# Cross-attention scores: a semaphore per half and a new interleaving of score and max matmuls on the tensor engine

A Trainium2 kernel in raw Bass, reviewed for correctness before it was run.

## The reference

~~~python
import numpy as np
import jax
import jax.numpy as jnp
def _softmax(x, axis=-1):
    return jax.nn.softmax(x, axis=axis)
def _gelu(x):
    return jax.nn.gelu(x, approximate=True)
def _silu(x):
    return jax.nn.silu(x)
def _sigmoid(x):
    return jax.nn.sigmoid(x)
def _layernorm(x, axis=-1, eps=1e-05):
    m = jnp.mean(x, axis=axis, keepdims=True)
    v = jnp.var(x, axis=axis, keepdims=True)
    return (x - m) / jnp.sqrt(v + eps)
def _scatter_add(tgt, idx, src, axis=0):
    return tgt.at[idx].add(src)
def _segment_sum(src, seg, n):
    return jax.ops.segment_sum(src, seg, n)
kernel_name = 'mk_decoder_postln_d1_seqx_r4_b3bbca'
def setup_inputs(seed: int=0):
    np.random.seed(seed)
    _w = jnp.asarray
    def _rec_inputs():
        import jax
        import jax.numpy as jnp
        _rk = jax.random.key(seed)
        x = 7.22e-05 + 1 * jax.random.normal(jax.random.fold_in(_rk, 1), (32, 128, 512), jnp.float32)
        _lenS = 128 - jax.random.randint(jax.random.fold_in(_rk, 7), (32,), 0, max(1, 128 // 4) + 1, jnp.int32)
        _lenS2 = 128 - jax.random.randint(jax.random.fold_in(_rk, 8), (32,), 0, max(1, 128 // 4) + 1, jnp.int32)
        _ctx_2048P = jax.random.normal(jax.random.fold_in(_rk, 11), (32, 16, 512), jnp.float32)
        _ctx_2048c = jax.random.dirichlet(jax.random.fold_in(_rk, 511), 0.3 * jnp.ones((16,), jnp.float32), (32, 128))
        _ctx_2048t = jnp.einsum('bsk,bkd->bsd', _ctx_2048c, _ctx_2048P)
        _ctx_2048t = _ctx_2048t * jax.lax.rsqrt(jnp.mean(jnp.square(_ctx_2048t)) + 1e-12) * 0.953939
        ctx_2048 = 4.13588e-05 + 0.999923 * (_ctx_2048t + 0.3 * jax.random.normal(jax.random.fold_in(_rk, 611), (32, 128, 512), jnp.float32))
        return (x, ctx_2048)
    x, ctx_2048 = _rec_inputs()
    def _L0_attn_setup():
        import jax, jax.numpy as jnp
        import numpy as np
        D_MODEL = 512
        N_HEADS = 16
        HEAD_DIM = D_MODEL // N_HEADS
        ROPE_THETA = 10000.0
        BATCH = 2
        SEQ_LEN = 512
        def _apply_rope(x):
            S = x.shape[2]
            inv_freq = 1.0 / ROPE_THETA ** (jnp.arange(0, HEAD_DIM, 2, dtype=jnp.float32) / HEAD_DIM)
            t = jnp.arange(S, dtype=jnp.float32)
            freqs = jnp.outer(t, inv_freq)
            cos = jnp.cos(freqs)
            sin = jnp.sin(freqs)
            x1 = x[..., 0::2]
            x2 = x[..., 1::2]
            rot = jnp.stack([x1 * cos - x2 * sin, x1 * sin + x2 * cos], axis=-1)
            return rot.reshape(x.shape)
        key = jax.random.key(seed)
        ks = jax.random.split(key, 5)
        scale = 1.0 / np.sqrt(D_MODEL)
        x = jax.random.normal(ks[0], (BATCH, SEQ_LEN, D_MODEL), dtype=jnp.float32)
        Wq = jax.random.normal(ks[1], (D_MODEL, D_MODEL), dtype=jnp.float32) * scale
        Wk = jax.random.normal(ks[2], (D_MODEL, D_MODEL), dtype=jnp.float32) * scale
        Wv = jax.random.normal(ks[3], (D_MODEL, D_MODEL), dtype=jnp.float32) * scale
        Wo = jax.random.normal(ks[4], (D_MODEL, D_MODEL), dtype=jnp.float32) * scale
        return {'x': x, 'Wq': Wq, 'Wk': Wk, 'Wv': Wv, 'Wo': Wo}
    _L0_attn_all = _L0_attn_setup()
    _L0_attn_in = {k: v for k, v in _L0_attn_all.items() if k in ('Wq', 'Wk', 'Wv', 'Wo')}
    del _L0_attn_all
    def _L0_xattn_setup():
        import jax, jax.numpy as jnp
        import numpy as np
        N_HEAD = 8
        key = jax.random.key(seed)
        k1, k2, k3 = jax.random.split(key, 3)
        B, D, L = (4, 256, 512)
        q = jax.random.normal(k1, (B, D, L), dtype=jnp.float32)
        k = jax.random.normal(k2, (B, D, L), dtype=jnp.float32)
        v = jax.random.normal(k3, (B, D, L), dtype=jnp.float32)
        gamma = jnp.ones((), dtype=jnp.float32)
        return {'q': q, 'k': k, 'v': v, 'gamma': gamma}
    _L0_xattn_all = _L0_xattn_setup()
    _L0_xattn_in = {k: v for k, v in _L0_xattn_all.items() if k in ('gamma',)}
    del _L0_xattn_all
    def _L0_ffn_setup():
        import jax, jax.numpy as jnp
        import numpy as np
        EPS = 1e-05
        def rms_norm(x):
            return x * jax.lax.rsqrt(jnp.mean(x * x, axis=-1, keepdims=True) + EPS)
        def act_quant(x):
            scale = 127.0 / jnp.clip(jnp.max(jnp.abs(x), axis=-1, keepdims=True), 1e-05)
            q = jnp.clip(jnp.round(x * scale), -128.0, 127.0) / scale
            return x + jax.lax.stop_gradient(q - x)
        def weight_quant(w):
            scale = 1.0 / jnp.clip(jnp.mean(jnp.abs(w)), 1e-05)
            q = jnp.clip(jnp.round(w * scale), -1.0, 1.0) / scale
            return w + jax.lax.stop_gradient(q - w)
        def bitlinear158(x, w, b):
            xq = act_quant(rms_norm(x))
            wq = weight_quant(w)
            return jnp.einsum('bsd,od->bso', xq, wq) + b
        def layer_norm(x, g, b):
            mu = jnp.mean(x, axis=-1, keepdims=True)
            var = jnp.mean((x - mu) ** 2, axis=-1, keepdims=True)
            return (x - mu) * jax.lax.rsqrt(var + EPS) * g + b
        key = jax.random.key(seed)
        ks = jax.random.split(key, 3)
        d, inner = (512, 2048)
        x = jax.random.normal(ks[0], (4, 512, d), dtype=jnp.float32)
        w1 = jax.random.normal(ks[1], (inner, d), dtype=jnp.float32) * 0.02
        b1 = jnp.zeros((inner,), jnp.float32)
        ln_g = jnp.ones((inner,), jnp.float32)
        ln_b = jnp.zeros((inner,), jnp.float32)
        w2 = jax.random.normal(ks[2], (d, inner), dtype=jnp.float32) * 0.02
        b2 = jnp.zeros((d,), jnp.float32)
        return {'x': x, 'w1': w1, 'b1': b1, 'ln_g': ln_g, 'ln_b': ln_b, 'w2': w2, 'b2': b2}
    _L0_ffn_all = _L0_ffn_setup()
    _L0_ffn_in = {k: v for k, v in _L0_ffn_all.items() if k in ('w1', 'b1', 'ln_g', 'ln_b', 'w2', 'b2')}
    del _L0_ffn_all
    return {'x': x, 'ctx_2048': ctx_2048, 'L0_attn_Wq': _L0_attn_in['Wq'], 'L0_attn_Wk': _L0_attn_in['Wk'], 'L0_attn_Wv': _L0_attn_in['Wv'], 'L0_attn_Wo': _L0_attn_in['Wo'], 'L0_xattn_gamma': _L0_xattn_in['gamma'], 'L0_ffn_w1': _L0_ffn_in['w1'], 'L0_ffn_b1': _L0_ffn_in['b1'], 'L0_ffn_ln_g': _L0_ffn_in['ln_g'], 'L0_ffn_ln_b': _L0_ffn_in['ln_b'], 'L0_ffn_w2': _L0_ffn_in['w2'], 'L0_ffn_b2': _L0_ffn_in['b2']}
def reference(x, ctx_2048, L0_attn_Wq, L0_attn_Wk, L0_attn_Wv, L0_attn_Wo, L0_xattn_gamma, L0_ffn_w1, L0_ffn_b1, L0_ffn_ln_g, L0_ffn_ln_b, L0_ffn_w2, L0_ffn_b2):
    import jax
    import jax.numpy as jnp
    def _L0_attn_ref(x, Wq, Wk, Wv, Wo):
        import jax, jax.numpy as jnp
        import numpy as np
        D_MODEL = 512
        N_HEADS = 16
        HEAD_DIM = D_MODEL // N_HEADS
        ROPE_THETA = 10000.0
        BATCH = 2
        SEQ_LEN = 512
        def _apply_rope(x):
            S = x.shape[2]
            inv_freq = 1.0 / ROPE_THETA ** (jnp.arange(0, HEAD_DIM, 2, dtype=jnp.float32) / HEAD_DIM)
            t = jnp.arange(S, dtype=jnp.float32)
            freqs = jnp.outer(t, inv_freq)
            cos = jnp.cos(freqs)
            sin = jnp.sin(freqs)
            x1 = x[..., 0::2]
            x2 = x[..., 1::2]
            rot = jnp.stack([x1 * cos - x2 * sin, x1 * sin + x2 * cos], axis=-1)
            return rot.reshape(x.shape)
        B, S, _ = x.shape
        q = (x @ Wq.T).reshape(B, S, N_HEADS, HEAD_DIM).transpose(0, 2, 1, 3)
        k = (x @ Wk.T).reshape(B, S, N_HEADS, HEAD_DIM).transpose(0, 2, 1, 3)
        v = (x @ Wv.T).reshape(B, S, N_HEADS, HEAD_DIM).transpose(0, 2, 1, 3)
        q = _apply_rope(q)
        k = _apply_rope(k)
        scores = jnp.einsum('bhqd,bhkd->bhqk', q, k) / np.sqrt(HEAD_DIM).astype(np.float32)
        causal = jnp.tril(jnp.ones((S, S), dtype=bool))
        scores = jnp.where(causal, scores, -jnp.inf)
        attn = jax.nn.softmax(scores, axis=-1)
        out = jnp.einsum('bhqk,bhkd->bhqd', attn, v)
        out = out.transpose(0, 2, 1, 3).reshape(B, S, N_HEADS * HEAD_DIM)
        return out @ Wo.T
    def _L0_xattn_ref(q, k, v, gamma):
        import jax, jax.numpy as jnp
        import numpy as np
        N_HEAD = 8
        B, Dq, Lq = q.shape
        Dv, Lk = (v.shape[-2], v.shape[-1])
        h = N_HEAD
        dq = Dq // h
        dv = Dv // h
        qh = q.reshape(B, h, dq, Lq)
        kh = k.reshape(B, h, dq, Lk)
        vh = v.reshape(B, h, dv, Lk)
        scale = 1.0 / jnp.sqrt(jnp.asarray(dq, dtype=q.dtype))
        qk = jnp.einsum('bhdq,bhdl->bhql', qh, kh) * scale
        sm = jax.nn.softmax(qk, axis=-1)
        ret = jnp.einsum('bhql,bhdl->bhdq', sm, vh)
        ret = ret.reshape(B, Dv, Lq)
        return gamma * ret
    def _L0_ffn_ref(x, w1, b1, ln_g, ln_b, w2, b2):
        import jax, jax.numpy as jnp
        import numpy as np
        EPS = 1e-05
        def rms_norm(x):
            return x * jax.lax.rsqrt(jnp.mean(x * x, axis=-1, keepdims=True) + EPS)
        def act_quant(x):
            scale = 127.0 / jnp.clip(jnp.max(jnp.abs(x), axis=-1, keepdims=True), 1e-05)
            q = jnp.clip(jnp.round(x * scale), -128.0, 127.0) / scale
            return x + jax.lax.stop_gradient(q - x)
        def weight_quant(w):
            scale = 1.0 / jnp.clip(jnp.mean(jnp.abs(w)), 1e-05)
            q = jnp.clip(jnp.round(w * scale), -1.0, 1.0) / scale
            return w + jax.lax.stop_gradient(q - w)
        def bitlinear158(x, w, b):
            xq = act_quant(rms_norm(x))
            wq = weight_quant(w)
            return jnp.einsum('bsd,od->bso', xq, wq) + b
        def layer_norm(x, g, b):
            mu = jnp.mean(x, axis=-1, keepdims=True)
            var = jnp.mean((x - mu) ** 2, axis=-1, keepdims=True)
            return (x - mu) * jax.lax.rsqrt(var + EPS) * g + b
        h = jax.nn.silu(bitlinear158(x, w1, b1))
        h = jax.nn.gelu(h, approximate=False)
        h = layer_norm(h, ln_g, ln_b)
        return bitlinear158(h, w2, b2)
    x = _layernorm(x + _L0_attn_ref(x, L0_attn_Wq, L0_attn_Wk, L0_attn_Wv, L0_attn_Wo), axis=-1)
    x = _layernorm(x + _L0_xattn_ref(x, ctx_2048, ctx_2048, L0_xattn_gamma), axis=-1)
    x = _layernorm(x + _L0_ffn_ref(x, L0_ffn_w1, L0_ffn_b1, L0_ffn_ln_g, L0_ffn_ln_b, L0_ffn_w2, L0_ffn_b2), axis=-1)
    return x
_drawn_inputs = setup_inputs
def setup_inputs(seed=0):
    import zlib
    import numpy as np
    out = dict(_drawn_inputs(seed))
    spreads = {'L0_ffn_b1': (0.0, 0.1),
     'L0_ffn_ln_g': (1.0, 0.2),
     'L0_ffn_ln_b': (0.0, 0.1),
     'L0_ffn_b2': (0.0, 0.1)}
    factors = {}
    for name, (base, spread) in spreads.items():
        noise = np.random.default_rng([zlib.crc32(name.encode()), seed]).standard_normal(out[name].shape)
        drawn = base * np.exp(spread * noise) if base else spread * noise
        out[name] = jnp.asarray(drawn.astype(out[name].dtype))
    for name, factor in factors.items():
        out[name] = (out[name] * factor).astype(out[name].dtype)
    return out
~~~

## The kernel before

This version passed the check below.

Parts that the change does not touch are left out, as marked.

~~~python
from contextlib import ExitStack
import concourse.bass as bass
import numpy as np
from concourse import mybir
F32 = mybir.dt.float32
F32R = mybir.dt.float32r
BF16 = mybir.dt.bfloat16
ALU = mybir.AluOpType
ACT = mybir.ActivationFunctionType
AX = mybir.AxisListType
P = 128
S = 128
D = 512
KC = D // P
NH = 16
DH = D // NH
HPC = P // DH
XH = 8
XD = S // XH
F = 2048
FC = F // P
EPS = 1e-5
MASKED = -1e30
PARTS = 2
X_BANDS = ((0, 0, 1), (1, 0, 2))
C_BANDS = ((0, 0, 2), (2, 0, 1))
STACK = 3 * XD
ROWS = STACK + PARTS
HALF = P // 2
ROUND = 12582912.0
def rows(ap, b, n=P):
    return ap[bass.ds(b * n, n), :]
def later(b):
    return not (isinstance(b, int) and b == 0)
def pipeline(eng, NB, depth, step, also=None):
    for t in range(depth + 1):
# ... lines 37 to 39 left out
    with eng.Fori(depth + 1, NB) as t:
        step(t, lambda k: True)
    for t in range(NB, NB + depth):
        step(t, lambda k: t - k < NB)
def self_attention(nc, NB, t_in, scratch):
    with ExitStack() as ctx:
        def sb(name, shape, dt=F32):
            return ctx.enter_context(nc.sbuf_tensor("a_" + name, shape, dt))
        def sem(name):
            return ctx.enter_context(nc.semaphore("a_" + name))
# ... lines 50 to 89 left out
        bank = [ctx.enter_context(nc.psum_tensor(f"a_bank{i}", [P, D], F32)) for i in range(8)]
# ... lines 91 to 110 left out
        trT_done = sem("trT_done")
        score_done = sem("score_done")
        smax_done = sem("smax_done")
        sub_done = sem("sub_done")
        exp_done = sem("exp_done")
        pT_done = sem("pT_done")
        pT_act = sem("pT_act")
# ... lines 118 to 133 left out
        CONSTS = 4 + HPC
        block = ctx.enter_context(nc.Block())
        @block.sync
        def _(sp):
# ... lines 138 to 180 left out
            with sp.Fori(4, NB) as t:
                step(t, lambda k: True)
            for t in range(NB, NB + 3):
                step(t, lambda k: t - k < NB)
# ... lines 185 to 249 left out
        def _(act):
# ... lines 251 to 267 left out
            def k_transposed(b):
                act.wait_ge(tr_done, 2 * b + 1)
                if later(b):
                    act.wait_ge(score_done, 4 * b)
                for j in range(HPC):
                    lo, hi = DH * j, DH * (j + 1)
# ... lines 274 to 276 left out
            def q_transposed(b):
                act.wait_ge(tr_done, 2 * b + 2)
                if later(b):
                    act.wait_ge(score_done, 4 * b)
                act.activation(qT[:, :, :], q_ps[:, :].rearrange("p (c n) -> p c n", c=KC),
                               ACT.Copy).then_inc(trT_done, 1)
            def exponentials(b, g):
                act.wait_ge(sub_done, 4 * b + 2 * g + 2)
                act.activation(prob[:, 8 * g:8 * g + 8, :], prob[:, 8 * g:8 * g + 8, :], ACT.Exp,
                               scale=float(1.0 / np.sqrt(np.float32(DH)))).then_inc(exp_done, 1)
            def prob_transposed(b, g):
                act.wait_ge(pT_done, 4 * b + g + 1)
# ... lines 289 to 315 left out
        def _(dve):
# ... lines 317 to 342 left out
            def maxima(b, g):
                dve.wait_ge(score_done, 4 * b + g + 1)
                dve.tensor_reduce(smax[:, 4 * g:4 * g + 4], bank[g][:, :].rearrange("p (h n) -> p h n", h=4), AX.X,
                                  ALU.max).then_inc(smax_done, 1)
            def shift(b, g):
                dve.wait_ge(smax_done, 4 * b + g + 1)
# ... lines 349 to 421 left out
        def _(pe):
# ... lines 423 to 429 left out
            def project(b, n):
                ps = (q_ps, k_ps, v_ps)[n]
                if n == 1:
                    pe.wait_ge(xT_split, b + 1)
                if not later(b):
                    pe.wait_ge(w_lo_done, (2, 1, 3)[n])
                if n < 2 and later(b):
# ... lines 437 to 449 left out
            def scores(b, c):
# ... lines 451 to 459 left out
                pe.matmul(bank[c][:, :], qT[:, c, :], kT[:, c, :, :].rearrange("p j n -> p (j n)"),
                          start=True, stop=False)
                pe.matmul(bank[c][:, :], ident_b[:, :], mask4[:, :, :].rearrange("p j n -> p (j n)"),
                          start=False, stop=True).then_inc(score_done, 1)
            def transpose_out(b):
                pe.wait_ge(o_done, 2 * b + 2)
# ... lines 466 to 469 left out
            def out_projection(b):
# ... lines 471 to 474 left out
                else:
                    pe.wait_ge(v_done, b + 2)
                if not later(b):
                    pe.wait_ge(w_lo_done, 4)
                triple(v_ps[:, :], oT_hi, oT_lo, wo_hi, wo_lo).then_inc(out_done, 1)
            def transpose_prob(b, g):
                pe.wait_ge(exp_done, 2 * b + g // 2 + 1)
                for h in range(4 * g, 4 * g + 4):
                    last = pe.transpose(bank[g][:, (h % 4) * P:(h % 4 + 1) * P], prob[:, h, :], ident[:, :])
                last.then_inc(pT_done, 1)
            def attend(b, g):
# ... lines 486 to 493 left out
                for h in range(8):
                    last = pe.matmul(av[:, h * (DH + 1):(h + 1) * (DH + 1)], probT[:, 8 * g + h, :],
                                     v1[:, 8 * g + h, :], start=True, stop=True)
                last.then_inc(av_done, 1)
            def step(t, on):
                if on(2):
                    transpose_prob(t - 2, 3)
                    attend(t - 2, 0)
                    attend(t - 2, 1)
                if on(1):
                    transpose(t - 1, q_rot, q_ps, q_rope, 4 * (t - 1) + 4)
                if on(0):
                    project(t, 1)
                if on(1):
                    scores(t - 1, 0)
                if on(2):
                    transpose_out(t - 2)
                if on(1):
                    scores(t - 1, 1)
                    scores(t - 1, 2)
                if on(0):
                    project(t, 0)
                if on(1):
                    scores(t - 1, 3)
                if on(2):
                    out_projection(t - 2)
                if on(0):
                    transpose(t, k_rot, k_ps, k_rope, 4 * t + 5)
                if on(1):
                    transpose_prob(t - 1, 0)
                    transpose_prob(t - 1, 1)
                if on(0):
                    project(t, 2)
                if on(1):
                    transpose_prob(t - 1, 2)
            pe.wait_ge(const_ld, 16 * CONSTS)
            pipeline(pe, NB, 2, step)
def cross_attention(nc, NB, t_in, scratch, ffn_stage, ffn_abs):
    XG = XH // 2
    PAIRS = XH * KC // 2
    UNITS = XH * KC
    STEPS = XH
    def half(e, n=ROWS):
        return slice(HALF * e, HALF * e + n)
    def bank_of(k):
        return k % 3
    with ExitStack() as ctx:
        def sb(name, shape, dt=F32):
            return ctx.enter_context(nc.sbuf_tensor("b_" + name, shape, dt))
        def sem(name):
            return ctx.enter_context(nc.semaphore("b_" + name))
        xs = [[sb(f"xs{p}{g}", [P, 2, D], F32R) for g in range(2)] for p in range(2)]
        cs = [[sb(f"cs{p}{g}", [P, 2, D], F32R) for g in range(2)] for p in range(2)]
        ident = sb("ident", [P, P])
        cT_in = sb("cT_in", [P, KC, S])
        vT = [sb(f"vT{p}", [P, KC, XH, 2 * XD]) for p in range(2)]
        prob = [sb(f"prob{i}", [P, D]) for i in range(8)]
        smax = [sb(f"smax{g}", [P, 2, 2, KC]) for g in range(2)]
        neg_max = [sb(f"neg_max{g}", [XG * KC, P]) for g in range(2)]
        max_part = [sb(f"max_part{g}", [XG * KC, PARTS, P], F32R) for g in range(2)]
        heads = [sb(f"heads{g}", [P, D]) for g in range(2)]
        den = sb("den", [P, XH * D // P])
        rcp = sb("rcp", [P, XH * D // P])
        gamma = sb("gamma", [P, 1])
        rden = sb("rden", [P, XH * D // P])
        m_ps = [ctx.enter_context(nc.psum_tensor(f"b_m{i}", [P, 2, D], F32)) for i in range(2)]
        e_ps = [ctx.enter_context(nc.psum_tensor(f"b_e{i}", [P, D], F32)) for i in range(3)]
        av_ps = ctx.enter_context(nc.psum_tensor("b_av", [P, D], F32))
        const_ld = sem("const_ld")
        ones_done = sem("ones_done")
        stack_ld = [[sem(f"stack_ld{p}{g}") for g in range(2)] for p in range(2)]
        cT_ld = sem("cT_ld")
        vT_done = sem("vT_done")
        score_done = sem("score_done")
        exp_done = sem("exp_done")
        max_score = sem("max_score")
        max_done = sem("max_done")
        mt_done = sem("mt_done")
        neg_done = sem("neg_done")
        part_done = sem("part_done")
        max_ld = [[sem(f"max_ld{p}{g}") for g in range(2)] for p in range(2)]
        av_done = sem("av_done")
        heads_done = sem("heads_done")
        heads_st = [sem(f"heads_st{g}") for g in range(2)]
        den_ld = sem("den_ld")
        rden_done = sem("rden_done")
        rden_st = sem("rden_st")
        pool_passed = sem("pool_passed")
        ffn_ld = [sem(f"ffn_ld{m}") for m in range(2)]
        ffn_sums = sem("ffn_sums")
        STACK_LOADS = 2 * (len(X_BANDS) + len(C_BANDS))
        MAX_LOADS = 2 * PARTS
        block = ctx.enter_context(nc.Block())
        def after(s, p):
            return s + p, 1 - p
        def before(s, p):
            return (s + p - 1, 1 - p)
        def pairs(eng, pair):
            pair(0, True, False)
            if NB > 4:
                with eng.Fori(1, NB // 2 - 1) as s:
                    pair(s, False, False)
            pair(NB // 2 - 1, False, True)
        @block.sync
        def _(sp):
            def load_stacks(s, p, g):
                b = 2 * s + p
                def part_rows(src, e, part, n):
                    rows_of = src[bass.ds(b * (PARTS * P) + part * P, n * P), :].rearrange(
                        "(r h) q -> r h q", h=XH)
                    return rows_of[:, XG * g + 2 * e:XG * g + 2 * e + 2, :]
                for e in range(2):
                    for band, part, n in X_BANDS:
                        at = HALF * e + XD * band
                        sp.dma_start(xs[p][g][at:at + n * XD, :, :].bitcast(F32),
                                     part_rows(scratch["x_part"], e, part, n)).then_inc(stack_ld[p][g], 16)
                    for band, part, n in C_BANDS:
                        at = HALF * e + XD * band
                        sp.dma_start(cs[p][g][at:at + n * XD, :, :].bitcast(F32),
                                     part_rows(scratch["c_part"], e, part, n)).then_inc(stack_ld[p][g], 16)
            def load_cT(b):
                sp.dma_start(cT_in[:, :, :].rearrange("p c n -> p (c n)"), rows(t_in["ctxT"], b)).then_inc(cT_ld, 16)
            def store_heads(b, g):
                sp.wait_ge(heads_done, 2 * b + g + 1)
                sp.dma_start(scratch["heads"][bass.ds(b * (2 * P) + g * P, P), :], heads[g][:, :]).then_inc(
                    heads_st[g], 16)
            def load_den(b):
                for g in range(2):
                    sp.wait_ge(heads_st[g], 16 * b + 16)
                    src = scratch["heads"][bass.ds(b * (2 * P) + g * P, P), :].rearrange(
                        "(h r) q -> h r q", r=2 * XD)[:, XD, :]
                    sp.dma_start(den[64 * g:64 * (g + 1), :], src).then_inc(den_ld, 16)
            def store_rden(b):
                sp.wait_ge(rden_done, 2 * b + 3)
                sp.dma_start(scratch["rden"][bass.ds(b * P, P), :], rden[:, :]).then_inc(rden_st, 16)
            sp.wait_ge(ones_done, 2)
            load_stacks(0, 0, 0)
            sp.dma_start(ident[:, :], t_in["ident"]).then_inc(const_ld, 16)
            sp.dma_start(gamma[:, :], t_in["gamma"].partition_broadcast(P)).then_inc(const_ld, 16)
            sp.wait_ge(ones_done, 4)
            load_stacks(0, 0, 1)
            load_cT(0)
            for g in range(2):
                sp.wait_ge(ones_done, 6 + 2 * g)
                load_stacks(0, 1, g)
            def load_weights(m, c):
                cols = slice(c * F, (c + 1) * F)
                sp.dma_start(ffn_stage[m][:, cols], t_in[("w1T", "w2T")[m]][:, cols]).then_inc(ffn_ld[m], 16)
            def step(s, p, first, last, load, weights=((), ())):
                t = 2 * s + p
                if not last:
                    sp.wait_ge(vT_done, t + 1)
                    load_cT(t + 1)
                if not first:
                    store_heads(t - 1, 1)
                    load_den(t - 1)
                if load:
                    sp.wait_ge(score_done, PAIRS * t + PAIRS // 2)
                    load_stacks(s + 1, p, 0)
                for m, c in weights[0]:
                    load_weights(m, c)
                if not first:
                    store_rden(t - 1)
                store_heads(t, 0)
                if load:
                    sp.wait_ge(score_done, PAIRS * t + PAIRS)
                    load_stacks(s + 1, p, 1)
                for m, c in weights[1]:
                    load_weights(m, c)
            def pair(s, first, last):
                weights = [((), ()), ((), ())]
                if first:
                    weights = [(((0, 0),), ((0, 1),)), (((0, 2),), ((0, 3),))]
                if last:
                    weights[0] = (((1, 0), (1, 1)), ((1, 2), (1, 3)))
                step(s, 0, first, False, not last, weights[0])
                step(s, 1, False, last, not last, weights[1])
            pairs(sp, pair)
            store_heads(NB - 1, 1)
            load_den(NB - 1)
            store_rden(NB - 1)
            for g in range(2):
                sp.wait_ge(heads_st[g], 16 * NB)
            sp.wait_ge(rden_st, 16 * NB)
        @block.gpsimd
        def _(pool):
            n = 0
            for c in (cs[0][0], cs[0][1], cs[1][0], cs[1][1]):
                for e in range(2):
                    pool.memset(c[HALF * e + 32:HALF * (e + 1), :, :].bitcast(F32), 1.0).then_inc(ones_done, 1)
                    n += 1
                    pool.wait_ge(ones_done, n)
            for v in vT:
                pool.memset(v[:, :, :, XD:2 * XD], 1.0).then_inc(ones_done, 1)
                n += 1
                pool.wait_ge(ones_done, n)
            def values(s, p, first=False):
                b = 2 * s + p
                pool.wait_ge(cT_ld, 16 * b + 16)
                if not first:
                    pool.wait_ge(av_done, STEPS * (b - 1))
                pool.sem_inc(pool_passed, 1)
                pool.tensor_scalar(vT[p][:, :, :, 0:XD], cT_in[:, :, :].rearrange("p c (h d) -> p c h d", h=XH),
                                   1.0, 0.0, ALU.mult, ALU.add).then_inc(vT_done, 1)
            def store_max(s, p, g, first=False):
                at = 4 * (2 * s + p) + 2 * g
                pool.wait_ge(neg_done, 2 * (2 * s + p) + g + 1)
                if not first:
                    s_before, p_before = before(s, p)
                    pool.wait_ge(max_ld[p_before][g], 16 * MAX_LOADS * s_before + 16 * MAX_LOADS)
                pool.sem_inc(pool_passed, 1)
                pool.tensor_scalar(max_part[g][:, 0, :], neg_max[g][:, :], 1.0, 0.0, ALU.mult, ALU.add).then_inc(
                    part_done, 1)
                pool.wait_ge(part_done, at + 1)
                pool.tensor_tensor(max_part[g][:, 1, :], neg_max[g][:, :], max_part[g][:, 0, :].bitcast(F32),
                                   ALU.subtract).then_inc(part_done, 1)
                pool.wait_ge(part_done, at + 2)
                pool.sem_inc(pool_passed, 1)
                for e in range(2):
                    for j in range(PARTS):
                        row = HALF * e + STACK + j
                        pool.dma_start(xs[p][g][row:row + 1, :, :].rearrange("r h q -> r (h q)").bitcast(F32),
                                       max_part[g][2 * KC * e:2 * KC * (e + 1), j, :].bitcast(F32)).then_inc(max_ld[p][g], 16)
            values(0, 0, first=True)
            store_max(0, 0, 0, first=True)
            def step(s, p, first, last):
                store_max(s, p, 1, first=first)
                if not last:
                    values(*after(s, p), first=first)
                    store_max(*after(s, p), 0)
            def pair(s, first, last):
                step(s, 0, first, False)
                step(s, 1, False, last)
            pairs(pool, pair)
        @block.scalar
        def _(act):
            def copy_heads(b, g, first=False):
                act.wait_ge(av_done, STEPS * b + KC * (g + 1))
                if not first:
                    act.wait_ge(heads_st[g], 16 * b)
                act.activation(heads[g][:, :], av_ps[:, :], ACT.Copy).then_inc(heads_done, 1)
            def evict_max(b, g, first=False):
                act.wait_ge(mt_done, 2 * b + g + 1)
                if not first:
                    act.wait_ge(part_done, 4 * b + 2 * g - 2)
                act.activation(neg_max[g][:, :], m_ps[0][0:XG * KC, 0, 0:P], ACT.Copy).then_inc(neg_done, 1)
            def step(t, first, second=False, last=False):
                for n in range(STEPS):
                    for j in range(XG):
                        k = XG * n + j
                        if j % 2 == 0:
                            act.wait_ge(score_done, PAIRS * t + k // 2 + 1)
                        if j == 0 and not (first and n < 2):
                            act.wait_ge(av_done, STEPS * t + n - 1)
                        act.activation(prob[k % 8][:, :], e_ps[bank_of(k)][:, :], ACT.Exp, scale=0.25).then_inc(
                            exp_done, 1)
                    if n == 0:
                        evict_max(t, 1, first=first)
                    if n == 4 and not last:
                        evict_max(t + 1, 0)
                    if n == 0 and not first:
                        copy_heads(t - 1, 1, first=second)
                    if n == 4:
                        copy_heads(t, 0, first=first)
            def pair(s, first, last):
                step(2 * s, first)
                step(2 * s + 1, False, second=first, last=last)
            evict_max(0, 0, first=True)
            pairs(act, pair)
            copy_heads(NB - 1, 1)
        @block.vector
        def _(dve):
            def pair_max(b, u):
                slot, qc = divmod(u, KC)
                g, j = divmod(slot, 2)
                dve.wait_ge(max_score, PAIRS * b + u + 1)
                dve.tensor_reduce(smax[g][:, :, j, qc], m_ps[u % 2][:, :, :], AX.X, ALU.max,
                                  negate=True).then_inc(max_done, 1)
            def reciprocals(b, first=False):
                dve.wait_ge(den_ld, 32 * b + 32)
                dve.reciprocal(rcp[:, :], den[:, :]).then_inc(rden_done, 1)
                dve.wait_ge(rden_done, 2 * b + 2)
                if not first:
                    dve.wait_ge(rden_st, 16 * b)
                dve.tensor_scalar(rden[:, :], rcp[:, :], gamma[:, 0:1], None, ALU.mult).then_inc(rden_done, 1)
            dve.memset(rcp[:, :], 0.0).then_inc(rden_done, 1)
            dve.wait_ge(rden_done, 1)
            for u in range(PAIRS):
                pair_max(0, u)
            dve.wait_ge(const_ld, 32)
            def step(s, p, first, second, last):
                t = 2 * s + p
                for n in range(STEPS):
                    if not last:
                        for j in range(2):
                            pair_max(t + 1, 2 * n + j)
                    if n == 5 and not first:
                        reciprocals(t - 1, first=second)
                    if last and n in (0, STEPS - 1):
                        m = min(n, 1)
                        dve.wait_ge(ffn_ld[m], 16 * KC)
                        for c in range(KC):
                            dve.tensor_reduce(ffn_abs[:, m, c:c + 1], ffn_stage[m][:, c * F:(c + 1) * F], AX.X,
                                              ALU.add, apply_absolute_value=True).then_inc(ffn_sums, 1)
            def pair(s, first, last):
                step(s, 0, first, False, False)
                step(s, 1, False, first, last)
            pairs(dve, pair)
            reciprocals(NB - 1)
            dve.wait_ge(ffn_sums, 2 * KC)
        @block.tensor
        def _(pe):
            def max_unit(s, p, u, first=False, after_mt=None):
                b = 2 * s + p
                slot, qc = divmod(u, KC)
                g, j = divmod(slot, 2)
                if u % (PAIRS // 2) == 0:
                    pe.wait_ge(stack_ld[p][g], 16 * STACK_LOADS * s + 16 * STACK_LOADS)
                if not (first and u < 2):
                    pe.wait_ge(max_done, PAIRS * b + u - 1)
                if after_mt is not None:
                    pe.wait_ge(neg_done, after_mt)
                for e in range(2):
                    last = pe.matmul(m_ps[u % 2][:, e, :], xs[p][g][half(e, STACK), j, qc * P:(qc + 1) * P],
                                     cs[p][g][half(e, STACK), j, :], start=True, stop=True)
                last.then_inc(max_score, 1)
            def transpose_max(s, p, g, beside):
                pe.wait_ge(max_done, beside)
                pe.transpose(m_ps[0][0:XG * KC, 0, 0:P], smax[g][:, :, :, :].rearrange("p e b c -> p (e b c)"),
                             ident[:, :]).then_inc(mt_done, 1)
            def products(s, p, n, first=False):
                b = 2 * s + p
                g, lc = divmod(n, KC)
                pe.wait_ge(exp_done, UNITS * b + XG * n + XG)
                if n == 0:
                    pe.wait_ge(vT_done, b + 1)
                if lc == 0 and not (first and g == 0):
                    pe.wait_ge(heads_done, 2 * b + g)
                for h in range(XG):
                    e, j = divmod(h, 2)
                    last = pe.matmul(av_ps[2 * XD * h:2 * XD * (h + 1), :], vT[p][:, lc, XG * g + h, :],
                                     prob[(XG * n + 2 * j + e) % 8][:, :], start=(lc == 0), stop=(lc == KC - 1))
                last.then_inc(av_done, 1)
            def score_unit(s, p, u, first):
                t = 2 * s + p
                n, j = divmod(u, 2)
                g, lc = divmod(n, KC)
                if u % (PAIRS // 2) == 0:
                    pe.wait_ge(max_ld[p][g], 16 * MAX_LOADS * s + 16 * MAX_LOADS)
                if u >= 1:
                    pe.wait_ge(exp_done, UNITS * t + 2 * u - 1)
                elif not first:
                    pe.wait_ge(exp_done, UNITS * t)
                for e in range(2):
                    last = pe.matmul(e_ps[bank_of(2 * u + e)][:, :], cs[p][g][half(e), j, lc * P:(lc + 1) * P],
                                     xs[p][g][half(e), j, :], start=True, stop=True)
                last.then_inc(score_done, 1)
            def step(s, p, first, second, last):
                t = 2 * s + p
                for n in range(STEPS):
                    score_unit(s, p, 2 * n, first)
                    if not last:
                        for u in (2 * n, 2 * n + 1):
                            after_mt = {2: 2 * t + 2, 10: 2 * t + 3}.get(u)
                            max_unit(*after(s, p), u, after_mt=after_mt)
                    score_unit(s, p, 2 * n + 1, first)
                    if n:
                        products(s, p, n - 1, first=first)
                    elif not first:
                        products(*before(s, p), STEPS - 1)
                    if n == 0:
                        transpose_max(s, p, 1, PAIRS * (t + 1) + (0 if last else 1))
                    if n == 4 and not last:
                        transpose_max(*after(s, p), 0, PAIRS * (t + 1) + 9)
            def pair(s, first, last):
                step(s, 0, first, False, False)
                step(s, 1, False, first, last)
            pe.wait_ge(ones_done, 10)
            pe.wait_ge(const_ld, 32)
            for u in range(PAIRS):
                max_unit(0, 0, u, first=True, after_mt=1 if u == 10 else None)
                if u == 9:
                    transpose_max(0, 0, 0, 9)
            pairs(pe, pair)
            products(NB // 2 - 1, 1, STEPS - 1)
def feed_forward(nc, NB, t_in, scratch, stage, w_abs, out):
    N1 = F // D
    B1_ROWS = 3
    LAG = 4
    with ExitStack() as ctx:
        def sb(name, shape, dt=F32):
            return ctx.enter_context(nc.sbuf_tensor("c_" + name, shape, dt))
        def sem(name):
            return ctx.enter_context(nc.semaphore("c_" + name))
        w1 = sb("w1", [P, KC, F], BF16)
        w2 = sb("w2", [P, FC, D], BF16)
        w_sum = sb("w_sum", [P, 2])
        w_mean = sb("w_mean", [P, 2])
        w_scale = sb("w_scale", [P, 2])
        ones = sb("ones", [P, P])
        ident = sb("ident", [P, P])
        ident_b = sb("ident_b", [P, P], BF16)
        b1_in = sb("b1_in", [1, F])
        b1_lo = sb("b1_lo", [1, F], F32R)
        b1_rows = sb("b1_rows", [B1_ROWS, F], F32R)
        ln_g = sb("ln_g", [P, F])
        ln_b = sb("ln_b", [P, F])
        b2 = sb("b2", [P, D])
        neg_half = sb("neg_half", [P, 1])
        magic = sb("magic", [P, 1])
        head = sb("head", [P, D])
        rden = sb("rden", [P, D])
        x1 = sb("x1", [P, D])
        x2_head = sb("x2_head", [P, D])
        x2_sum = sb("x2_sum", [P, D])
        x2 = sb("x2", [P, D])
        up_bn = sb("up_bn", [P, 6])
        up_mv = sb("up_mv", [P, 2])
        up_var = sb("up_var", [P, 1])
        up_rstd = sb("up_rstd", [P, 1])
        up_max = sb("up_max", [P, 1])
        up_ratio = sb("up_ratio", [P, 1])
        up_ms = sb("up_ms", [P, 1])
        up_rms = sb("up_rms", [P, 1])
        up_top = sb("up_top", [P, 1])
        up_inv = sb("up_inv", [P, 1])
        up_q = sb("up_q", [P, 1])
        up_dq = sb("up_dq", [P, LAG])
        up_dq_move = sb("up_dq_move", [P, LAG])
        up_undq = sb("up_undq", [P, 1])
        up_undq_part = sb("up_undq_part", [P, B1_ROWS], F32R)
        undqT = sb("undqT", [B1_ROWS, P], F32R)
        xq_f = sb("xq_f", [P, D])
        xq = sb("xq", [P, D], BF16)
        xqT = sb("xqT", [P, KC, P], BF16)
        h_act = sb("h_act", [P, F])
        square = sb("square", [P, F])
        mid_sum = sb("mid_sum", [P, 1])
        mid_neg = sb("mid_neg", [P, 1])
# ... lines 933 to 954 left out
        h_ps = ctx.enter_context(nc.psum_tensor("c_h", [P, N1, D], F32))
        xqT_ps = ctx.enter_context(nc.psum_tensor("c_xqT_ps", [P, D], F32))
        hqT_ps = [ctx.enter_context(nc.psum_tensor(f"c_hqT_ps{i}", [P, 2 * D], BF16)) for i in range(2)]
        y_ps = ctx.enter_context(nc.psum_tensor("c_y_ps", [P, D], F32))
# ... lines 959 to 1021 left out
        CONSTS = 3
        VECTORS = 3
# ... lines 1024 to 1062 left out
        def _(pool):
# ... lines 1064 to 1113 left out
            def undo_scale(b):
# ... lines 1115 to 1125 left out
                pool.tensor_tensor(up_undq_part[:, 2:3], up_undq[:, :], up_undq_part[:, 0:1].bitcast(F32),
                                   ALU.subtract).then_inc(undq_done, 1)
            def take_scale(b, new=True):
                if new:
                    pool.wait_ge(up_scales, 4 * b + 4)
# ... lines 1131 to 1135 left out
            def move_scale(b):
                pool.wait_ge(dq_taken, b + 1)
                if not isinstance(b, int) or b >= LAG - 1:
                    pool.wait_ge(silu_done, b - LAG + 2)
                pool.sem_inc(pool_passed, 1)
# ... lines 1141 to 1170 left out
            def step(t, on):
# ... lines 1172 to 1191 left out
                if on(2):
                    take_scale(t - 2)
                elif drained(t, 2):
                    take_scale(t - 2, new=False)
                if on(5):
                    mid_variance(t - 5)
                if on(2):
                    move_scale(t - 2)
                elif drained(t, 2):
                    move_scale(t - 2)
                if on(5):
# ... lines 1203 to 1283 left out
        def _(dve):
            def mean(m):
                dve.tensor_reduce(w_sum[:, m:m + 1], w_abs[:, m, :], AX.X, ALU.add).then_inc(w_red, 1)
                dve.wait_ge(w_tot, m + 1)
                dve.tensor_scalar(w_mean[:, m:m + 1], y_ps[:, m:m + 1], 1.0 / (D * F), EPS, ALU.mult,
                                  ALU.max).then_inc(w_red, 1)
                dve.wait_ge(w_red, 3 * m + 2)
                dve.reciprocal(w_scale[:, m:m + 1], w_mean[:, m:m + 1]).then_inc(w_red, 1)
            def clip(m, c):
                part = stage[m][:, c * F:(c + 1) * F]
                dve.wait_ge(w_scaled, KC * m + c + 1)
                dve.tensor_scalar(part, part, ROUND - 1.0, ROUND + 1.0, ALU.max, ALU.min).then_inc(w_clipped, 1)
            def x2_stats(b):
                if later(b):
# ... lines 1298 to 1326 left out
            def x2_max(b):
                if later(b):
                    dve.wait_ge(up_scales, 4 * b - 3)
                dve.wait_ge(x2_done, b + 1)
                dve.tensor_reduce(up_max[:, :], x2[:, :], AX.X, ALU.max, apply_absolute_value=True).then_inc(
                    up_max_done, 1)
            def offset(b):
# ... lines 1334 to 1337 left out
            def x2_scales(b):
# ... lines 1339 to 1342 left out
                if later(b):
                    dve.wait_ge(undq_done, 3 * b)
                    dve.wait_ge(dq_taken, b)
                dve.tensor_scalar(up_top[:, :], up_max[:, :], up_rms[:, 0:1], 1e-5, ALU.mult, ALU.max).then_inc(
                    up_scales, 1)
                dve.wait_ge(up_scales, 4 * b + 1)
# ... lines 1349 to 1354 left out
            def h_max(b):
                if later(b):
                    dve.wait_ge(dn_scales, 3 * b - 2)
                dve.wait_ge(h_ln_done, b + 1)
                dve.tensor_reduce(dn_max[:, :], h_ln[:, :], AX.X, ALU.max, apply_absolute_value=True).then_inc(
                    dn_max_done, 1)
            def down(b):
# ... lines 1362 to 1385 left out
            def h_scales(b):
                dve.wait_ge(dn_max_done, b + 1)
                dve.wait_ge(dn_rms_done, b + 1)
                if later(b):
                    dve.wait_ge(rounded, b)
                    dve.wait_ge(dn_dq_done, b)
                dve.tensor_scalar(dn_top[:, :], dn_max[:, :], dn_rms[:, 0:1], 1e-5, ALU.mult, ALU.max).then_inc(
                    dn_scales, 1)
                dve.wait_ge(dn_scales, 3 * b + 1)
# ... lines 1395 to 1459 left out
        def _(pe):
            pe.wait_ge(const_ld, 16 * CONSTS)
            for m in range(2):
                pe.wait_ge(w_red, 3 * m + 1)
                pe.matmul(y_ps[:, m:m + 1], ones[:, :], w_sum[:, m:m + 1], start=True, stop=True).then_inc(w_tot, 1)
            def transpose_h(b, g):
                pe.wait_ge(hq_done, b + 1)
# ... lines 1467 to 1481 left out
            def multiply_up(b):
                pe.wait_ge(xqT_done, 2 * b + 2)
                if not later(b):
                    pe.wait_ge(w_done, KC)
                    pe.wait_ge(b1_rows_ld, 32)
                else:
                    pe.wait_ge(silu_done, b)
                for n in range(N1):
                    pe.matmul(h_ps[:, n, :], undqT[:, :], b1_rows[:, n * D:(n + 1) * D], start=True, stop=False)
                for n in range(N1):
                    for c in range(KC):
# ... lines 1493 to 1514 left out
def decoder_layer(nc, NB, t_in, out):
    def dram(name, shape, dt=F32):
        return nc.dram_tensor(name, shape, dt, kind="Internal").ap()
# ... lines 1518 to 1525 left out
    with ExitStack() as ctx:
        stage = [ctx.enter_context(nc.sbuf_tensor(f"stage{m}", [P, KC * F], F32)) for m in range(2)]
        w_abs = ctx.enter_context(nc.sbuf_tensor("w_abs", [P, 2, KC], F32))
# ... lines 1529 to 1545 left out
def kernel(**inputs):
# ... lines 1547 to 1550 left out
    NB = x.shape[0]
# ... lines 1552 to 1566 left out
    t_in = {k[3:]: nc.dram_tensor(k, v.shape, mybir.dt.from_np(v.dtype), kind="ExternalInput").ap()
# ... lines 1568 to 1570 left out
    out = nc.dram_tensor("out_0", (NB * P, D), F32, kind="ExternalOutput").ap()
# ... lines 1572 to 1575 left out
~~~

## The change

The change lets each half of a score pair be published and consumed by itself. `score_done` becomes two semaphores, one per half `e`, so the scalar engine can start the exponential of one score bank without waiting for its partner. On the tensor engine the second score unit of every step is split, and its two halves are placed after the first and second `max_unit`. Each half then waits only for the exponential that frees its own bank, so the scalar engine should see a more even supply of scores.

~~~diff
--- before.py
+++ after.py
@@ -563,9 +563,9 @@
         ones_done = sem("ones_done")
         stack_ld = [[sem(f"stack_ld{p}{g}") for g in range(2)] for p in range(2)]
         cT_ld = sem("cT_ld")
         vT_done = sem("vT_done")
-        score_done = sem("score_done")
+        score_done = [sem(f"score_done{e}") for e in range(2)]
         exp_done = sem("exp_done")
         max_score = sem("max_score")
         max_done = sem("max_done")
         mt_done = sem("mt_done")
@@ -647,17 +647,19 @@
                 if not first:
                     store_heads(t - 1, 1)
                     load_den(t - 1)
                 if load:
-                    sp.wait_ge(score_done, PAIRS * t + PAIRS // 2)
+                    for e in range(2):
+                        sp.wait_ge(score_done[e], PAIRS * t + PAIRS // 2)
                     load_stacks(s + 1, p, 0)
                 for m, c in weights[0]:
                     load_weights(m, c)
                 if not first:
                     store_rden(t - 1)
                 store_heads(t, 0)
                 if load:
-                    sp.wait_ge(score_done, PAIRS * t + PAIRS)
+                    for e in range(2):
+                        sp.wait_ge(score_done[e], PAIRS * t + PAIRS)
                     load_stacks(s + 1, p, 1)
                 for m, c in weights[1]:
                     load_weights(m, c)
             def pair(s, first, last):
@@ -740,10 +742,9 @@
             def step(t, first, second=False, last=False):
                 for n in range(STEPS):
                     for j in range(XG):
                         k = XG * n + j
-                        if j % 2 == 0:
-                            act.wait_ge(score_done, PAIRS * t + k // 2 + 1)
+                        act.wait_ge(score_done[k % 2], PAIRS * t + k // 2 + 1)
                         if j == 0 and not (first and n < 2):
                             act.wait_ge(av_done, STEPS * t + n - 1)
                         act.activation(prob[k % 8][:, :], e_ps[bank_of(k)][:, :], ACT.Exp, scale=0.25).then_inc(
                             exp_done, 1)
@@ -833,31 +834,29 @@
                     e, j = divmod(h, 2)
                     last = pe.matmul(av_ps[2 * XD * h:2 * XD * (h + 1), :], vT[p][:, lc, XG * g + h, :],
                                      prob[(XG * n + 2 * j + e) % 8][:, :], start=(lc == 0), stop=(lc == KC - 1))
                 last.then_inc(av_done, 1)
-            def score_unit(s, p, u, first):
+            def score(s, p, u, halves, first):
                 t = 2 * s + p
                 n, j = divmod(u, 2)
                 g, lc = divmod(n, KC)
                 if u % (PAIRS // 2) == 0:
                     pe.wait_ge(max_ld[p][g], 16 * MAX_LOADS * s + 16 * MAX_LOADS)
-                if u >= 1:
-                    pe.wait_ge(exp_done, UNITS * t + 2 * u - 1)
-                elif not first:
-                    pe.wait_ge(exp_done, UNITS * t)
-                for e in range(2):
-                    last = pe.matmul(e_ps[bank_of(2 * u + e)][:, :], cs[p][g][half(e), j, lc * P:(lc + 1) * P],
-                                     xs[p][g][half(e), j, :], start=True, stop=True)
-                last.then_inc(score_done, 1)
+                free = max(2 * u + halves[-1] - 2, 0)
+                if free > 0 or not first:
+                    pe.wait_ge(exp_done, UNITS * t + free)
+                for e in halves:
+                    pe.matmul(e_ps[bank_of(2 * u + e)][:, :], cs[p][g][half(e), j, lc * P:(lc + 1) * P],
+                              xs[p][g][half(e), j, :], start=True, stop=True).then_inc(score_done[e], 1)
             def step(s, p, first, second, last):
                 t = 2 * s + p
                 for n in range(STEPS):
-                    score_unit(s, p, 2 * n, first)
-                    if not last:
-                        for u in (2 * n, 2 * n + 1):
-                            after_mt = {2: 2 * t + 2, 10: 2 * t + 3}.get(u)
-                            max_unit(*after(s, p), u, after_mt=after_mt)
-                    score_unit(s, p, 2 * n + 1, first)
+                    score(s, p, 2 * n, (0, 1), first)
+                    for j in range(2):
+                        if not last:
+                            u = 2 * n + j
+                            max_unit(*after(s, p), u, after_mt={2: 2 * t + 2, 10: 2 * t + 3}.get(u))
+                        score(s, p, 2 * n + 1, (j,), first)
                     if n:
                         products(s, p, n - 1, first=first)
                     elif not first:
                         products(*before(s, p), STEPS - 1)
~~~

## The check

The check is the build for the chip, then a run in the instruction-level simulator with its race detector on. The run must end, and the outputs must be finite and agree with the reference within bounds. The ways it can end:

A. it passes
B. a data race: two accesses to the same memory (SBUF, PSUM or DRAM) that nothing orders, a PSUM bank conflict among them
C. a semaphore race: a wait that different increments can meet, or an increment or clear that is not ordered with a wait and can change what the wait sees
D. deadlock or hang: instructions wait on each other for ever, whether the build finds the cycle, the simulator stops, or the run times out
E. NaN or inf turns up in an output or on the way
F. wrong values: finite, but they differ from the reference by more than the check allows
G. a read of memory that was never written or still holds another tile's data, or an access out of bounds
H. the build refuses the kernel: no space, an operand or instruction that the hardware rules do not allow, or a check of the builder such as low-precision accumulation
I. the chip stops the program with an error

## The review, before the run

**PSUM score banks (`e_ps`, three of them), the riskiest part.** PE writes the bank of unit k = 2u+e, `bank_of(k)` = k % 3, and ACT reads it. Reuse within a batch needs exponential k-3 finished, so `exp_done` must reach 32t + k - 2. The new code waits for `free = max(2 * u + halves[-1] - 2, 0)`.
- For `(0, 1)` this is 2u-1. That is right for k = 2u+1 and more than enough for k = 2u.
- For `(0,)` it is 2u-2 = k-2, exact.
- For `(1,)` it is 2u-1 = k-2, exact.

**Batch boundary.** The bank index restarts although 32 % 3 = 2, so the last users are k=29 in bank 2, k=30 in bank 0 and k=31 in bank 1. In a later batch u=0 has `free` 0 and waits for 32t, which covers all three. Unit u=1, half 0 (k=2) again waits for 32t. In the very first batch k=0, 1, 2 touch fresh banks and skip the wait, and k=3 waits for 1. `first` is true only for t=0.

**Score to exponential.** ACT waits with `act.wait_ge(score_done[k % 2], PAIRS * t + k // 2 + 1)`. PE increments `score_done[e]` once per u, in rising u, which makes 16 per semaphore per batch (512 at NB=32). For k = 2u+e the target is 16t+u+1, exactly the increment of that matmul. Each semaphore has one incrementing engine, and increments follow program order, so no other increment can satisfy a wait early.

**Stack reload (`xs`, `cs`).** SP overwrites `xs[p][0]` and `cs[p][0]` after both semaphores reach 16t+8. Units u=0..7 are exactly g=0, and both halves are waited for. The g=1 reload uses 16t+16 on both. The `max_unit` reads of the same batch precede these scores on PE. Pool's max rows in `xs` are ordered through `mt_done` and `neg_done`, which are untouched.

**Lost implied order.** The old semaphore also told ACT that both max units of the step were past. No ACT access relied on that: `evict_max` waits on `mt_done`, `copy_heads` on `av_done`, and the reuse of `prob` on `av_done`.

**Deadlock.** The moved code adds one order: `max_unit(2n+1)` now follows score k = 4n+2, which waits for 4n exponentials of the batch. Of PE's work, exponential 4n-1 waits for scores from step n-1, `av_done` up to products n-3, and at most an eviction whose transpose PE issued in an earlier step. None of these needs `max_unit(2n+1)`.
- With n=1, `after_mt` for u=2 needs `evict_max(t, 1)`, which follows exponentials 0..3. All four scores and the transpose are already issued in n=0.
- With n=5, u=10 needs the eviction ACT does at n=4, whose transpose PE issued at the end of n=4.
- With n=0, t>0, ACT's k=0 needs `av_done` 8t-1, reached at n=7 of the batch before. `products(7)` of that batch then feeds ACT's n=1.

**Max path.** The order of `max_unit` calls against `transpose_max` is the same as before, so `m_ps[0]` and its waits on `max_done` and `neg_done` keep their meaning. The last step skips max units but still issues both halves.

**Row tiles.** Halves start at partitions 0 and 64. Neighbouring score and max matmuls of the two halves write different banks: there are three score banks and four max banks, and one for `av_ps`, eight in all. The Trainium skill's PSUM page forbids two row tiles in one bank at once; here reuse of a bank always has a reader's semaphore between the writers.

**Rest.** The `max_ld` wait sits on u=0 and u=8, both even, so the split units never need it. `free` is a Python integer, so the loop expression has the old form. One more semaphore in this phase is harmless. Operands, dtypes and accumulation flags are unchanged, so the values are too.

The place deserving the least trust is the `free` expression at the batch boundary; the numbers above close it.

A 95%, B 1.5%, C 1%, D 1%, E 0.2%, F 0.5%, G 0.3%, H 0.4%, I 0.1%.
Forecast: A

## The result

The version passed the check. It also gave the right result on a Trainium2 chip.

## An earlier try

An earlier version of this change failed with a data race:

~~~text
PsumBankConflict: PSUM bank conflict (core 0): PE WRITE(b_e1) and the earlier Activation READ(b_e1) both use PSUM bank 5, partitions 0-31, and nothing orders them: the earlier instruction is Activation instruction #424 and engine PE is only synchronized with Activation instructions through #423. Two engines may not access one 2048-byte PSUM bank within the same 32-partition quadrant at the same time, reads included and whether or not their bytes overlap (here partitions 0-127 on Activation and 0-127 on PE): the bank is one single-ported RAM per partition and the hardware does not arbitrate. On trn2 the NEFF runs to completion and NRT reports TRAINIUM_NC_ERROR_TYPE_PSUM_COLLISION (NRT_EXEC_COMPLETED_WITH_ERR, code 1004), a colliding read can return corrupted data and a colliding Activation or DVE write is mostly dropped; measured for every pairing of a PE write, an Activation read or write and a DVE read or write in one block, clean across quadrants and across banks. Order the two with a semaphore wait, or put them on different banks. (neuron-cc's scheduler fences such pairs, in a pass concourse does not run; Tile serializes the accesses to each PSUM bank.)
[cut]
~~~

From that version to this one:

~~~diff
--- before.py
+++ after.py
@@ -835,19 +835,19 @@
                     last = pe.matmul(av_ps[2 * XD * h:2 * XD * (h + 1), :], vT[p][:, lc, XG * g + h, :],
                                      prob[(XG * n + 2 * j + e) % 8][:, :], start=(lc == 0), stop=(lc == KC - 1))
                 last.then_inc(av_done, 1)
             def score(s, p, u, halves, first):
                 t = 2 * s + p
                 n, j = divmod(u, 2)
                 g, lc = divmod(n, KC)
                 if u % (PAIRS // 2) == 0:
                     pe.wait_ge(max_ld[p][g], 16 * MAX_LOADS * s + 16 * MAX_LOADS)
-                free = 2 * u + halves[-1] - 2
+                free = max(2 * u + halves[-1] - 2, 0)
                 if free > 0 or not first:
                     pe.wait_ge(exp_done, UNITS * t + free)
                 for e in halves:
                     pe.matmul(e_ps[bank_of(2 * u + e)][:, :], cs[p][g][half(e), j, lc * P:(lc + 1) * P],
                               xs[p][g][half(e), j, :], start=True, stop=True).then_inc(score_done[e], 1)
             def step(s, p, first, second, last):
                 t = 2 * s + p
                 for n in range(STEPS):
                     score(s, p, 2 * n, (0, 1), first)
~~~

## Why

The riskiest place is the reuse of the three score banks `e_ps`. PE writes unit k = 2u+e into `bank_of(k)`, which is k % 3, and ACT reads that bank in its exponential. Within a batch the previous user is k-3, so `exp_done` must have reached 32t + k - 2 before the write. The line `free = max(2 * u + halves[-1] - 2, 0)` gives 2u-2 for `(0,)`, and 2u-1 for `(1,)` and for `(0, 1)` with u ≥ 1. The last two are k-2 for the later half of the call, which also covers the earlier half.

The batch boundary is the exception, and there the earlier try decides. A batch has 32 units and 32 % 3 = 2, yet the numbering restarts at 0. The last users of the previous batch are therefore k=29 in bank 2, k=30 in bank 0 and k=31 in bank 1.

The earlier try had `free = 2 * u + halves[-1] - 2`, which is -1 for u=0 with halves `(0, 1)`. In every batch but the first, PE then waited for 32t - 1. That covers k=30, so writing k=0 into bank 0 was ordered, but k=31 was left out. Writing k=1 into bank 1 met that read.

The report fits: `PE WRITE(b_e1) and the earlier Activation READ(b_e1)`, with PE synchronised through #423 and the read at #424, one short. Bank 5 is also right if banks are given in allocation order: `b_m0` and `b_m1` take 0 to 3, `b_e0` to `b_e2` take 4 to 6. The diff between the two versions is only the `max(..., 0)`. With it u=0 waits for 32t, the target that the version before the change spelled out as `pe.wait_ge(exp_done, UNITS * t)`.

In the first batch `if free > 0 or not first:` skips the wait for k=0, 1 and 2, whose banks are fresh, and k=3 waits for one exponential. In later batches u=1 with `(0,)` has `free` 0 and waits for 32t, enough for k=2 in bank 2. Taking `halves[0]` in place of `halves[-1]` would leave the second half of each `(0, 1)` call with u ≥ 1 one exponential short (not run).

The scores reach ACT through `act.wait_ge(score_done[k % 2], PAIRS * t + k // 2 + 1)`. Each `score_done[e]` rises once per u on its own matmul, 16 per batch, so the target is that matmul's own increment. Keeping one wait for each pair, on half 0 only, would let ACT read the second bank before its matmul ended (not run).

SP reloads `xs` and `cs` after waiting on both semaphores at 16t+8 and 16t+16. Those counts cover units 0 to 7 (g=0) and then 8 to 15 (g=1). Waiting on half 0 alone would leave the last half-1 matmul of the group without an order from this semaphore (not run).

The new interleaving puts score k = 4n+2 before `max_unit(2n+1)`. That score waits for 4n exponentials of the batch, and the PE work behind them (scores, products and the transposes that ACT evicts in between) was issued in earlier steps. None of it needs `max_unit(2n+1)`, so no cycle closes. The calls of `max_unit` keep their order against `transpose_max`, and `after_mt` still guards u=2 and u=10.

The earlier report is cut after its first fault, so it does not say how many trips were affected. Nothing shown measures whether the finer interleaving is faster.

## On a chip

The version was also run on a Trainium2 chip and gave the right result, so what stays open is how far one right run goes for orderings that depend on timing. By the Trainium skill's "PSUM — Partial Sum Buffer" page the hardware does not arbitrate a bank collision, and colliding reads near the edge of the overlap can be wrong without an error. The ordering therefore rests on the waits in the code, and the evidence for it is the simulator run with its race detector; no chip timing is shown.

## The review in hindsight

The forecast was right. The step that decided it is the batch boundary: the review counted that "32 % 3 = 2, so the last users are k=29 in bank 2, k=30 in bank 0 and k=31 in bank 1" and that u=0 "has `free` 0 and waits for 32t, which covers all three". It also named "the `free` expression at the batch boundary" as the place deserving the least trust, which is where the earlier try failed.

Two small flaws remain. It wrote "For `(0, 1)` this is 2u-1" without the exception for u=0, where the unclamped value is -1; the next paragraph does give `free` 0 there, but the review never said that the `max` alone keeps the bank of k=31 safe.

The row-tile paragraph also claimed that "reuse of a bank always has a reader's semaphore between the writers". That is too wide. The products of four successive `lc` accumulate into `av_ps` with no reader in between. They are safe on that point because all of them contract over the full 128 partitions of `vT` and `prob`, so they are not different row tiles.

## What to carry to other kernels

When a ring of buffers is indexed by a counter that restarts each trip and the trip length is not a multiple of the ring, work out the last user of every slot by number; "three back" does not hold across the restart. When two special cases of a wait target are folded into one formula, put the first index into it: a value below zero puts the target below the count at which the trip before has finished, so the wait can be met too early. If a semaphore is split in two, revisit every waiter of the old one and check that each half it depends on is covered.
